# A change to a kernel

A Trainium2 kernel in raw Bass. Each change is traced through the code before it is run; then its result is given, and at the end why.

## The inputs

From the reference program:

~~~python
kernel_name = 'mk_decoder_preln_d2_seqx_r8_300c8e'
~~~

The reference program's inputs, by name, type and shape:

~~~text
x: float32 [4, 512, 128]
ctx_1024: float32 [4, 32, 128]
L0_attn_W_r: float32 [128, 128]
L0_attn_W_k: float32 [128, 128]
L0_attn_W_v: float32 [128, 128]
L0_attn_W_w: float32 [128, 128]
L0_attn_W_o: float32 [128, 128]
L0_attn_u: float32 [16, 8]
L0_attn_tm_r: float32 [128]
L0_attn_tm_k: float32 [128]
L0_attn_tm_v: float32 [128]
L0_attn_tm_w: float32 [128]
L0_attn_ln_w: float32 [8]
L0_attn_ln_b: float32 [8]
L0_xattn_Wq: float32 [128, 128]
L0_xattn_bq: float32 [128]
L0_xattn_Wk: float32 [128, 128]
L0_xattn_bk: float32 [128]
L0_ffn_wq: float32 [128, 128]
L0_ffn_wk: float32 [128, 128]
L0_ffn_wv: float32 [128, 128]
L0_ffn_wo: float32 [128, 128]
L0_ffn_w1: float32 [128, 512]
L0_ffn_w2: float32 [512, 128]
L0_ffn_w3: float32 [128, 512]
L0_ffn_attn_norm_w: float32 [128]
L0_ffn_ff_norm_w: float32 [128]
L0_ffn_moe_norm_w: float32 [128]
L0_ffn_router_w: float32 [128, 8]
L0_ffn_ew1: float32 [8, 128, 128]
L0_ffn_ew2: float32 [8, 128, 128]
L0_ffn_ew3: float32 [8, 128, 128]
L1_attn_W_qkv: float32 [128, 384]
L1_attn_b_qkv: float32 [384]
L1_attn_W_out: float32 [128, 128]
L1_attn_b_out: float32 [128]
L1_attn_rel_emb_k: float32 [129, 8]
L1_attn_rel_emb_v: float32 [129, 8]
L1_xattn_ln_l_w: float32 [128]
L1_xattn_ln_l_b: float32 [128]
L1_xattn_ln_c_w: float32 [128]
L1_xattn_ln_c_b: float32 [128]
L1_xattn_Wq: float32 [128, 1024]
L1_xattn_Wkv: float32 [128, 2048]
L1_xattn_Wo: float32 [1024, 128]
L1_xattn_bo: float32 [128]
L1_ffn_g_info: float32 [12, 2, 128]
L1_ffn_W_qkv: float32 [128, 384]
L1_ffn_W_proj: float32 [128, 128]
L1_ffn_b_proj: float32 [128]
~~~

## The kernel

This version passes the check below. Parts that the changes do not touch are left out, as marked.

~~~python
import concourse.bass as bass
from concourse import mybir
from contextlib import ExitStack, contextmanager
import numpy as np
B, T, D = 4, 512, 128
NT = B * T
H, HD = 16, 8
LC = 32
FF = 512
E, EH = 8, 128
XH, XD = 16, 64
REL = 64
# ... lines 13 to 21 left out
LOG_EXP = "natural_log_exp_and_others"
# ... lines 23 to 51 left out
    same = (head[:, None] == head[None, :]).astype(float)
# ... lines 53 to 79 left out
def semaphores(nc, tag):
    taken = []
    def sem(name):
        taken.append(nc.alloc_semaphore(f"{tag}_{name}"))
        return taken[-1]
    yield sem
    nc.clear_and_free_semaphores(taken)
    nc.all_engine_barrier()
# ... lines 88 to 90 left out
        def _(sp):
            sp.dma_start(g.x[:, :], ins["xT"]).then_inc(g.x_loaded, 16)
            sp.dma_start(g.const[:, :], ins["const"]).then_inc(g.const_loaded, 16)
            sp.dma_start(g.ctxT[:, :], ins["ctxT"]).then_inc(g.ctx_loaded, 16)
            sp.dma_start(g.ctx[:, :, :], ins["ctx"]).then_inc(g.ctx_loaded, 16)
            sp.dma_start(g.vec[:, :], ins["vec"]).then_inc(g.vec_loaded, 16)
            for n, (first, last) in enumerate(WEIGHT_GROUPS[:LAYER_0_GROUPS]):
                a, z = WEIGHT_COLS[first][0], sum(WEIGHT_COLS[last])
                sp.dma_start(g.weights[:, a:z], ins["weights"][:, a:z]).then_inc(g.weights_loaded[n], 16)
def load_layer_1(nc, g, ins):
    with nc.Block() as block:
        @block.sync
        def _(sp):
            for n in range(LAYER_0_GROUPS):
                sp.wait_ge(g.weights_loaded[n], 16)
            for n, (first, last) in list(enumerate(WEIGHT_GROUPS))[LAYER_0_GROUPS:]:
                a, z = WEIGHT_COLS[first][0], sum(WEIGHT_COLS[last])
                sp.dma_start(g.weights[:, a:z], ins["weights"][:, LAYER_WIDTH + a:LAYER_WIDTH + z])\
                    .then_inc(g.weights_loaded[n], 16)
def norm_stage(nc, g, tag, source, out, center, mean, chunks=B, width=T):
    with ExitStack() as ctx:
        sem = ctx.enter_context(semaphores(nc, tag))
        sq = ctx.enter_context(nc.sbuf_tensor(f"{tag}_sq", [D, chunks, width], fp32))
        sd = ctx.enter_context(nc.sbuf_tensor(f"{tag}_sd", [D, chunks, width], fp32))
        centered, squared, varied, rooted, logged, done = (
            sem(n) for n in ("centered", "squared", "varied", "rooted", "logged", "done"))
        with nc.Block() as block:
            @block.tensor
            def _(pe):
                pe.wait_ge(g.x_loaded, 16)
                pe.wait_ge(g.const_loaded, 16)
                pe.wait_ge(g.ctx_loaded, 32)
                for b in range(chunks):
                    nc.tensor.matmul(g.ps[:, b, 0:width], g.c(center), source(b), start=True, stop=True)\
                        .then_inc(centered, 1)
                for b in range(chunks):
                    pe.wait_ge(squared, b + 1)
                    nc.tensor.matmul(g.ps[:, B + b, 0:width], g.c(mean), sq[:, b, :], start=True, stop=True)\
                        .then_inc(varied, 1)
            @block.scalar
            def _(act):
                nc.scalar.preload_act_table_set(LOG_EXP)
                for b in range(chunks):
                    act.wait_ge(centered, b + 1)
                    nc.scalar.activation(sq[:, b, :], g.ps[:, b, 0:width], ACT.Square).then_inc(squared, 1)
                for b in range(chunks):
                    act.wait_ge(varied, b + 1)
                    nc.scalar.activation(sd[:, b, :], g.ps[:, B + b, 0:width], ACT.Ln, bias=g.eps[:, :])\
                        .then_inc(logged, 1)
                    act.wait_ge(logged, b + 1)
                    nc.scalar.activation(sd[:, b, :], sd[:, b, :], ACT.Exp, scale=-0.5).then_inc(rooted, 1)
            @block.vector
            def _(dve):
                for b in range(chunks):
                    dve.wait_ge(rooted, b + 1)
                    nc.vector.tensor_tensor(out(b), g.ps[:, b, 0:width], sd[:, b, :], ALU.mult).then_inc(done, 1)
def rwkv_stage(nc, g):
    with ExitStack() as ctx:
        sem = ctx.enter_context(semaphores(nc, "rw"))
        def sb(name, shape):
            return ctx.enter_context(nc.sbuf_tensor(f"rw_{name}", shape, fp32))
        xn = sb("xn", [D, B, T + 1])
# ... lines 153 to 157 left out
            def _(pool):
                nc.gpsimd.memset(xn[:, :, 0:1], 0.0).then_inc(zeroed, 1)
                nc.gpsimd.memset(g.eps[:, :], EPS).then_inc(zeroed, 1)
        norm_stage(nc, g, "rwln", lambda b: g.x[:, bass.ts(b, T)], lambda b: xn[:, b, 1:T + 1],
                   "center", "mean")
        NB = 4
# ... lines 164 to 179 left out
        sq, sd = sb("sq", [D, T]), sb("sd", [D, T])
        diffed, mixed, projected = sem("diffed"), sem("mixed"), sem("projected")
        evacuated, scaled, bonus_in, bonus, bonused = (
            sem(n) for n in ("evacuated", "scaled", "bonus_in", "bonus", "bonused"))
        vrepped, multiplied, scanned, read, summed, added, zero = (
            sem(n) for n in ("vrepped", "multiplied", "scanned", "read", "summed", "added", "zero"))
        centered, squared, averaged, logged, rooted, affine, gated, out_ready, added_x = (
            sem(n) for n in ("centered", "squared", "averaged", "logged", "rooted", "affine", "gated", "out_ready",
                             "added_x"))
        with nc.Block() as block:
# ... lines 190 to 222 left out
                def center(b):
                    pe.wait_ge(added, b + 1)
                    if b:
                        pe.wait_ge(affine, b)
                    else:
                        pe.wait_ge(bonused, B)
                    nc.tensor.matmul(g.ps[:, CENTER_BANK, :], g.c("hcenter"), o[:, b, :], start=True, stop=True)\
                        .then_inc(centered, 1)
                def mean(b):
                    pe.wait_ge(squared, b + 1)
                    if b:
                        pe.wait_ge(added_x, b)
                    nc.tensor.matmul(g.ps[:, MEAN_BANK, :], g.c("hmean"), sq[:, :], start=True, stop=True)\
                        .then_inc(averaged, 1)
# ... lines 237 to 302 left out
            def _(dve):
# ... lines 304 to 326 left out
                def add(b):
                    dve.wait_ge(summed, HD * (b + 1))
                    dve.wait_ge(bonused, b + 1)
                    nc.vector.tensor_tensor(o[:, b, :], g.ps[:, SUM_BANK + b % 2, :], vc[:, b, :], ALU.add)\
                        .then_inc(added, 1)
# ... lines 332 to 368 left out
def xattn_stage(nc, g):
    NTILE = NT // 128
    with ExitStack() as ctx:
        sem = ctx.enter_context(semaphores(nc, "xa"))
        def sb(name, shape):
            return ctx.enter_context(nc.sbuf_tensor(f"xa_{name}", shape, fp32))
        xn = sb("xn", [D, B, T])
# ... lines 376 to 380 left out
        k_proj, q_proj, k_ready, q_ready, scored, maxed, lowered, exped, totalled, inverted, normed = (
            sem(n) for n in ("k_proj", "q_proj", "k_ready", "q_ready", "scored", "maxed", "lowered", "exped",
                             "totalled", "inverted", "normed"))
        turned, pT_ready, attended, added = (sem(n) for n in ("turned", "pT_ready", "attended", "added"))
        scores = g.ps[:, 5, :].rearrange("p (n c) -> p n c", c=LC)
        with nc.Block() as block:
# ... lines 387 to 426 left out
            def _(dve):
# ... lines 428 to 430 left out
                nc.vector.tensor_tensor(p[:, :, :], scores, nmax[:, :].unsqueeze(2).broadcast_to([128, NTILE, LC]),
                                        ALU.add).then_inc(lowered, 1)
                dve.wait_ge(exped, 1)
                nc.vector.tensor_reduce(total[:, :], p[:, :, :], AX.X, ALU.add).then_inc(totalled, 1)
# ... lines 435 to 437 left out
                nc.vector.tensor_tensor(p[:, :, :], p[:, :, :],
                                        total[:, :].unsqueeze(2).broadcast_to([128, NTILE, LC]), ALU.mult)\
                    .then_inc(normed, 1)
                for b in range(B):
                    dve.wait_ge(attended, b + 1)
                    nc.vector.tensor_tensor(g.x[:, bass.ts(b, T)], g.ps[:, b, :], g.x[:, bass.ts(b, T)],
                                            ALU.add).then_inc(added, 1)
# ... lines 445 to 448 left out
UH = 8
# ... lines 450 to 456 stand in the diff
    S_GROUPS, ST_BANK, ST_BANKS, O_BANK = 2, 4, 3, 7
    S_LAG, V_LAG = 13, 3
    GATE_STEP, ROUTE_STEPS, LOGIT_STEP = 24, 8, 10
    def first_query(kt):
        return kt * 128 if causal else 0
    def keys_of(qt):
        return (qt + 1) * 128 if causal else T
# ... lines 464 to 469 left out
        return sum(has_queries(n) for n in range(p + 1))
    st_ring, st_slot, turn_slot = [], {}, {}
    for step in range(STEPS + S_LAG):
# ... lines 473 to 482 left out
    with ExitStack() as ctx:
        sem = ctx.enter_context(semaphores(nc, tag))
        def sb(name, shape, dt=fp32):
            return ctx.enter_context(nc.sbuf_tensor(f"{tag}_{name}", shape, dt))
# ... lines 487 to 491 left out
        with ExitStack() as inner:
            def isb(name, shape, dt=fp32):
                return inner.enter_context(nc.sbuf_tensor(f"{tag}_{name}", shape, dt))
# ... lines 495 to 503 left out
            projected, first, second, third, left, v_out = (
# ... lines 505 to 515 left out
            summed, densed, logged, inverted, divided, joined, made, taken = (
                sem(n) for n in ("summed", "densed", "logged", "inverted", "divided", "joined", "made", "taken"))
            ALL_STEPS = STEPS + S_LAG + V_LAG
# ... lines 519 to 522 left out
            with nc.Block() as block:
# ... lines 524 to 597 left out
                def _(pool):
# ... lines 599 to 605 left out
                    if front:
                        front.gpsimd(pool)
                    if causal:
                        for t in range(STEPS):
                            u, r = divmod(t, 8)
                            kt, pr = divmod(r, 2)
                            q0 = first_query(kt)
                            pool.wait_ge(exped, 2 * t + 2)
# ... lines 614 to 619 stand in the diff
                        for b in range(B):
                            for s, w in enumerate((wq, wk)):
                                if b >= 2:
                                    pe.wait_ge(left, 2 * (b - 2) + s + 1)
                                nc.tensor.matmul(g.ps[:, 2 * s + b % 2, :], w, xn[:, b, :], start=True, stop=True)\
# ... lines 625 to 663 left out
                    def mask_scores(step):
                        qt = step % 4
                        for par in range(2):
                            bank = 2 * (step % S_GROUPS) + par
# ... lines 668 to 729 left out
                    def output(b):
                        pe.wait_ge(joined, b + 1)
                        nc.tensor.matmul(g.ps[:, 2 * (b % 2), :], wo, o[:, b, :], start=True, stop=True)\
                            .then_inc(made, 1)
                    for step in range(ALL_STEPS):
# ... lines 735 to 745 left out
                        if front and step < S_LAG:
                            front.registers_pe(pe, step)
                        if gates and step < ROUTE_STEPS:
                            gates.route(pe, step)
                        if front and step == S_LAG - 1:
                            clear_output()
                        if step in OUT_STEP:
                            output(OUT_STEP[step])
                        if step in JOIN_STEP:
# ... lines 755 to 760 stand in the diff
                    output(B - 2)
                    join(B - 1)
                    output(B - 1)
                @block.scalar
                def _(act):
                    nc.scalar.preload_act_table_set(LOG_EXP)
                    def split():
                        for b in range(B):
                            for s in range(2):
                                act.wait_ge(projected, 3 * b + s + 1)
                                nc.scalar.activation(parts[:, b, s, 0, :], g.ps[:, 2 * s + b % 2, :], ACT.Identity,
                                                     scale=scale if s == 0 else 1.0).then_inc(first, 1)
# ... lines 773 to 815 left out
                    for step in range(ALL_STEPS):
# ... lines 817 to 819 left out
                        if 0 <= t < STEPS:
# ... lines 821 to 825 left out
                        if gates and step == GATE_STEP + 6:
                            gates.exp(act)
# ... lines 828 to 833 stand in the diff
                    act.wait_ge(joined, B - 2)
                    last = inverse[:, (B - 1) % 2, :]
                    nc.scalar.activation(last, g.ps[:, 2 * ((B - 1) % 2), :], ACT.Ln).then_inc(logged, 1)
                    act.wait_ge(logged, 1)
                    nc.scalar.activation(last, last, ACT.Exp, scale=-1.0).then_inc(inverted, 1)
                @block.vector
                def _(dve):
                    def split():
                        for b in range(B):
                            for s in range(2):
                                dve.wait_ge(first, 2 * b + s + 1)
# ... lines 845 to 890 left out
                    def add_out(b):
                        dve.wait_ge(made, b + 1)
                        take(b, g.ps[:, 2 * (b % 2), :]).then_inc(taken, 1)
                    for b in range(B):
                        if b < B - 1:
# ... lines 896 to 901 stand in the diff
                                                           inverse[:, b % 2, :], ALU.mult)
                        if patch is None:
                            quotient.then_inc(joined, 1)
                        else:
                            quotient.then_inc(divided, 1)
# ... lines 907 to 945 stand in the diff
        self.tiles = NT // 128
        self.p, self.hot1, self.hot2, self.rank = (
            sb(f"mo_{n}", [128, self.tiles, E]) for n in ("p", "hot1", "hot2", "rank"))
# ... lines 949 to 951 left out
        self.cleared, self.routed, self.copied, self.lowered, self.exped, self.step = (
# ... lines 953 to 982 left out
    def chain(self, dve):
# ... lines 984 to 994 left out
        for _ in range(7):
# ... lines 996 to 1005 left out
        for n, (rest, hot) in enumerate(((p, hot1), (hot2, hot2))):
# ... lines 1007 to 1023 left out
            if n == 0:
                nc.vector.scalar_tensor_tensor(out=hot2[:, :, :], in0=hot1[:, :, :], scalar=-2.0, in1=p[:, :, :],
                                               op0=ALU.mult, op1=ALU.add).then_inc(self.step, 1)
            else:
                nc.vector.tensor_tensor(hot1[:, :, :], hot1[:, :, :], hot2[:, :, :], ALU.add).then_inc(self.step, 1)
            yield
        dve.wait_ge(self.step, 16)
# ... lines 1031 to 1050 stand in the diff
            return ctx.enter_context(nc.sbuf_tensor(f"ex_{name}", shape, fp32))
# ... lines 1052 to 1060 stand in the diff
            def _(sp):
                for b in range(B):
                    if b >= 2:
                        sp.wait_ge(weighted, E * (b - 1))
                    sp.dma_start(gates[:, b % 2, :, :], gates_dram[:, b, :].partition_broadcast(128))\
                        .then_inc(gates_loaded[b % 2], 16)
            @block.tensor
            def _(pe):
                pe.wait_ge(g.weights_loaded[4], 16)
                def go_down(n):
                    b, i = divmod(n, NB)
# ... lines 1072 to 1124 stand in the diff
                        n = NB * b + ND + e
# ... lines 1126 to 1150 stand in the diff
    HG = XH // 4
    NP = 4
    CN, SC, TU, OUT = 4, 0, 2, 4
    TURN_LAG, OUT_LAG = 2, 3
    with ExitStack() as ctx:
        sem = ctx.enter_context(semaphores(nc, "la"))
        def sb(name, shape):
            return ctx.enter_context(nc.sbuf_tensor(f"la_{name}", shape, fp32))
        lat = sb("lat", [D, B, T])
        sq, sd = sb("sq", [D, B, T]), sb("sd", [D, B, T])
# ... lines 1161 to 1169 left out
        (centered, squared, varied, logged, rooted, scaled, lat_ready) = (
            sem(n) for n in ("centered", "squared", "varied", "logged", "rooted", "scaled", "lat_ready"))
        (k_made, k_copied, v_made, v_copied, a_made, a_copied, u_made, u_copied, scored, clipped,
         exped, totalled, inverted, normed, turned, pT_copied, made, added) = (sem(n) for n in (
# ... lines 1174 to 1176 left out
        with nc.Block() as block:
            @block.tensor
            def _(pe):
                nc.tensor.matmul(g.ps[:, CN, 0:B * LC], g.c("center"), g.ctxT[:, :], start=True, stop=True)\
                    .then_inc(c_centered, 1)
                for b in range(B):
                    nc.tensor.matmul(g.ps[:, b, :], g.c("center"), g.x[:, bass.ts(b, T)], start=True, stop=True)\
# ... lines 1184 to 1186 left out
                        nc.tensor.matmul(g.ps[:, CN, bass.ts(1, B * LC)], g.c("mean"), csq[:, :], start=True,
                                         stop=True).then_inc(c_varied, 1)
# ... lines 1189 to 1191 left out
                    nc.tensor.matmul(g.ps[:, B + b, :], g.c("mean"), sq[:, b, :], start=True, stop=True)\
# ... lines 1193 to 1261 left out
            def _(act):
# ... lines 1263 to 1284 left out
                for n in range(4):
                    act.wait_ge(a_made, n + 1)
                    of_parity = A[:, :, :].rearrange("p (i two) n -> p two i n", two=2)[:, n // 2, :, :]
                    nc.scalar.activation(of_parity[:, 4 * (n % 2):4 * (n % 2) + 4, :],
                                         g.ps[:, n, :].rearrange("p (i n) -> p i n", n=128), ACT.Identity,
                                         scale=XD ** -0.5).then_inc(a_copied, 1)
# ... lines 1291 to 1306 left out
            def _(dve):
# ... lines 1308 to 1337 left out
                def add(b):
                    dve.wait_ge(made, b + 1)
                    nc.vector.scalar_tensor_tensor(out=g.x[:, bass.ts(b, T)], in0=g.ps[:, OUT + b % 2, :],
                                                   scalar=g.v("bo"), in1=g.x[:, bass.ts(b, T)],
                                                   op0=ALU.add, op1=ALU.add).then_inc(added, 1)
# ... lines 1343 to 1352 left out
            def _(pool):
                for b in range(B):
                    pool.wait_ge(scaled, b + 1)
                    nc.gpsimd.tensor_scalar(lat[:, b, :], lat[:, b, :], g.v("ln_l_b"), None, ALU.add)\
                        .then_inc(lat_ready, 1)
                for n in range(NTILE):
                    pool.wait_ge(inverted, n + 1)
                    nc.gpsimd.tensor_tensor(p[:, n % NP, :, :], p[:, n % NP, :, :],
# ... lines 1361 to 1367 stand in the diff
    STEPS_B = T // SQ
    NSTEPS = B * STEPS_B
# ... lines 1370 to 1373 left out
    TAIL_LAG = STEPS_B + GS
    S_BANK, T_BANK, T_BANKS, V_BANK = 0, 4, 3, 7
    with ExitStack() as ctx:
        sem = ctx.enter_context(semaphores(nc, "re"))
        def sb(name, shape, dt=fp32):
            return ctx.enter_context(nc.sbuf_tensor(f"re_{name}", shape, dt))
        o_dram = nc.dram_tensor("re_o_scratch", [B, T // QG, 128, HD], fp32, kind="Internal").ap()
        q_dram = nc.dram_tensor("re_q_scratch", [NT, D], fp32, kind="Internal").ap()
# ... lines 1382 to 1388 stand in the diff
        q, k = sb("q", [D, B, T]), sb("k", [D, B, T])
        v9 = sb("v9", [128, B * QT, H, HD + 1])
        rel_k = sb("rel_k", [128, OCT, WIN])
        rel_v = sb("rel_v", [128, 256, HD])
# ... lines 1393 to 1399 stand in the diff
            sem(n) for n in ("projected", "copied", "scaled_bias", "swapped", "q_out", "bias_made",
                             "bias_added", "cleared"))
        qd = sb("qd", [128, 2, T // QG, H // 2])
        keys = sb("keys", [D, 2, 2, T])
        qbd = sb("qbd", [D, 2, SQ // 2, 4, 2])
# ... lines 1405 to 1411 stand in the diff
        o = sb("o", [128, 2, T // QG, HD])
# ... lines 1413 to 1416 left out
        (keys_set, keys_moved, qbd_ready, qrel_ready, far_ready, scored, maxed, exped, turned,
# ... lines 1418 to 1422 left out
        o_stored, ot_loaded, summed, logged, inverted, joined, divided, made, added = (
            sem(n) for n in ("o_stored", "ot_loaded", "summed", "logged", "inverted", "joined", "divided", "made",
# ... lines 1425 to 1428 left out
        ALL_STEPS = (B - 1) * STEPS_B + TAIL_LAG + 3
# ... lines 1430 to 1433 left out
        for step in range(ALL_STEPS):
# ... lines 1435 to 1439 left out
        def bank_of(*entry):
            return T_BANK + slot_of[entry] % T_BANKS
# ... lines 1442 to 1862 left out
class grouped_front:
    SCALE = HD ** -0.5
# ... lines 1865 to 1868 left out
        self.nc, self.g, self.xn, self.reg_o, self.rows_dram = nc, g, xn, reg_o, rows_dram
# ... lines 1870 to 1879 left out
        (self.centered, self.squared, self.varied, self.logged, self.rooted, self.normed) = (
            sem(f"x_{n}") for n in ("centered", "squared", "varied", "logged", "rooted", "normed"))
# ... lines 1882 to 1897 left out
        self.first, self.second, self.third, self.left, self.v_out = first, second, third, left, v_out
        self.root, self.q, self.k = pt[:, 0], pt[:, 1], pt[:, 2]
# ... lines 1900 to 1909 left out
            nc.tensor.matmul(g.ps[:, b, :], g.c("center"), g.x[:, bass.ts(b, T)], start=True, stop=True)\
# ... lines 1911 to 1915 left out
            nc.tensor.matmul(g.ps[:, 4 + b, :], g.c("mean"), self.nsq[:, b, :], start=True, stop=True)\
# ... lines 1917 to 1960 left out
        if step in self.TURN_STEP:
# ... lines 1962 to 1967 left out
        if step in self.VALUE_STEP:
# ... lines 1969 to 1989 left out
        def square(b):
            act.wait_ge(self.q_copied, b + 1)
            nc.scalar.activation(self.root[:, b, :], self.q[:, b, :], ACT.Square).then_inc(self.q_squared, 1)
# ... lines 1993 to 1995 left out
        def root(b):
            act.wait_ge(self.q_summed, b + 1)
            nc.scalar.activation(self.root[:, b, :], g.ps[:, b, :], ACT.Ln).then_inc(self.q_logged, 1)
            act.wait_ge(self.q_logged, b + 1)
            nc.scalar.activation(self.root[:, b, :], self.root[:, b, :], ACT.Exp, scale=-0.5)\
                .then_inc(self.q_rooted, 1)
# ... lines 2002 to 2038 left out
        if step in self.TURN_STEP:
# ... lines 2040 to 2043 left out
        if step in self.VALUE_STEP:
# ... lines 2045 to 2180 left out
def grouped_stage(nc, g):
    with ExitStack() as ctx:
        sem = ctx.enter_context(semaphores(nc, "gr"))
        def sb(name, shape, dt=fp32):
            return ctx.enter_context(nc.sbuf_tensor(f"gr_{name}", shape, dt))
        xn = sb("xn", [D, B, T])
        reg_o = sb("reg_o", [D, B, QG])
        rows_dram = nc.dram_tensor("gr_rows_scratch", [4, B, T], bf16, kind="Internal").ap()
        front = grouped_front(nc, g, xn, reg_o, rows_dram, sem, sb)
# ... lines 2190 to 2201 left out
        def _(dve):
            dve.wait_ge(g.const_loaded, 16)
            for to, name in ((g.ident_bf, "ident"), (g.lowered_bf, "lowered"), (g.loweredT_bf, "loweredT")):
                nc.vector.tensor_copy(to[:, :], g.c(name)).then_inc(g.cast, 1)
# ... lines 2206 to 2208 left out
        def _(sp):
            sp.wait_ge(g.x_loaded, 16)
            sp.wait_ge(g.const_loaded, 16)
            sp.wait_ge(g.vec_loaded, 16)
            for n in range(len(WEIGHT_GROUPS)):
                sp.wait_ge(g.weights_loaded[n], 16)
            sp.wait_ge(g.ctx_loaded, 32)
            sp.dma_start(out, g.x[:, :]).then_inc(g.stored, 16)
            sp.wait_ge(g.stored, 16)
def decoder_kernel(nc, ins, out):
    with ExitStack() as ctx:
        def sb(name, shape, dt=fp32):
            return ctx.enter_context(nc.sbuf_tensor(name, shape, dt))
        def sem(name):
            return ctx.enter_context(nc.semaphore(name))
# ... lines 2224 to 2227 left out
        g.eps = sb("eps", [D, 1])
        g.weights = sb("weights", [D, LAYER_WIDTH])
        g.ctxT = sb("ctxT", [D, B * LC])
        g.ctx = sb("ctx", [LC, B, D])
        g.ident_bf, g.lowered_bf, g.loweredT_bf = (sb(n, [D, D], bf16) for n in ("identb", "loweredb", "loweredTb"))
        g.ps = ctx.enter_context(nc.psum_tensor("ps", [D, 8, 512], fp32))
# ... lines 2234 to 2237 left out
        g.c = lambda n: g.const[:, CONST_COLS[n][0]:sum(CONST_COLS[n])]
        g.w = lambda n: g.weights[:, WEIGHT_COLS[n][0]:sum(WEIGHT_COLS[n])]
        g.v = lambda n: g.vec[:, VEC[n]:VEC[n] + 1]
        g.ones_dram, g.zeros_dram = ins["ones"], ins["zeros"]
        load_stage(nc, g, ins)
# ... lines 2243 to 2251 stand in the diff
def kernel(**inputs):
    import numpy as _np
# ... lines 2254 to 2265 left out
        _np.repeat(wvT.reshape(D, H, HD).transpose(0, 2, 1), HD, axis=2).reshape(D, HD * D),
# ... lines 2267 to 2297 left out
    ins = {}
    for n, a in arrays.items():
        arrays[n] = _np.ascontiguousarray(a)
        ins[n] = nc.dram_tensor(f"in_{n}", arrays[n].shape, _mybir.dt.from_np(arrays[n].dtype),
# ... lines 2302 to 2306 left out
~~~

## The check

Each version is built for the chip and then run in the instruction-level simulator with its race detector on. The run must end, and the outputs must be finite and agree with the reference within bounds. A version can fail by a data race, a semaphore race, a deadlock, NaN or inf, wrong values, a read of memory that it has not written, or a refusal by the build. The simulator fills memory that was never written with NaN and refuses most reads of bytes that still belong to an earlier tile.

## Change 1, to the kernel above

~~~diff
--- before.py
+++ after.py
@@ -450,7 +450,7 @@
 QUADS = B * H // 4
 STEPS = 8 * QUADS
 def attention_stage(nc, g, tag, xn, wq, wk, wv, group, scale, o, wo, take, patch=None, causal=False, classes=None,
-                    gates=None, front=None):
+                    gates=None, front=None, finish=None):
     KS = TERM_ROWS + (2 if classes else 0)
     KT = KS + 3
     NBUF, SLOTS = 4, 3
@@ -614,6 +614,8 @@
                             square = pt[:, (4 * u + kt) % SLOTS, 2 * pr:2 * pr + 2, q0:q0 + 128]
                             nc.gpsimd.affine_select(square, square, [[0, 2], [1, 128]], ALU.is_ge, 0.0, base=0,
                                                     channel_multiplier=-1).then_inc(selected, 1)
+                    if finish:
+                        finish.add(pool)
                 @block.tensor
                 def _(pe):
                     def project():
@@ -755,6 +757,9 @@
                             join(JOIN_STEP[step])
                         if gates and step == S_LAG - 1:
                             pe.wait_ge(gates.copied, 1)
+                    if finish:
+                        pe.wait_ge(exped, 2 * STEPS)
+                        finish.mean(pe)
                     if gates:
                         pe.wait_ge(exped, 2 * STEPS)
                         gates.turn(pe)
@@ -828,6 +833,11 @@
                         p = t - V_LAG
                         if p >= 0 and p % 8 == 7:
                             copy_output(p // 8)
+                        if finish and step == ALL_STEPS - 2:
+                            act.wait_ge(taken, 1)
+                            finish.square(act)
+                    if finish:
+                        finish.root(act)
                     if gates:
                         gates.copy(act)
                     act.wait_ge(summed, B)
@@ -896,6 +906,8 @@
                             invert(b)
                         if b >= 1:
                             add_out(b - 1)
+                        if finish and b == B - 1:
+                            finish.scale(dve)
                         dve.wait_ge(densed, b + 1)
                         dve.wait_ge(inverted, b + 1)
                         quotient = nc.vector.tensor_tensor(o[:, b, :], g.ps[:, 2 * (b % 2) + 1, :],
@@ -907,39 +919,34 @@
                             dve.wait_ge(divided, b + 1)
                             patch(b).then_inc(joined, 1)
                     add_out(B - 1)
-def rms_add_stage(nc, g, tag, weight, base, out, y):
-    with ExitStack() as ctx:
-        sem = ctx.enter_context(semaphores(nc, tag))
-        sq = ctx.enter_context(nc.sbuf_tensor(f"{tag}_sq", [D, B, T], fp32))
-        squared, averaged, logged, rooted, scaled, added = (
-            sem(n) for n in ("squared", "averaged", "logged", "rooted", "scaled", "added"))
-        with nc.Block() as block:
-            @block.tensor
-            def _(pe):
-                for b in range(B):
-                    pe.wait_ge(squared, b + 1)
-                    nc.tensor.matmul(g.ps[:, B + b, :], g.c("mean"), sq[:, b, :], start=True, stop=True)\
-                        .then_inc(averaged, 1)
-            @block.scalar
-            def _(act):
-                nc.scalar.preload_act_table_set(LOG_EXP)
-                for b in range(B):
-                    nc.scalar.activation(sq[:, b, :], y[:, b, :], ACT.Square).then_inc(squared, 1)
-                for b in range(B):
-                    act.wait_ge(averaged, b + 1)
-                    nc.scalar.activation(sq[:, b, :], g.ps[:, B + b, :], ACT.Ln, bias=g.eps[:, :])\
-                        .then_inc(logged, 1)
-                    act.wait_ge(logged, b + 1)
-                    nc.scalar.activation(sq[:, b, :], sq[:, b, :], ACT.Exp, scale=-0.5).then_inc(rooted, 1)
-            @block.vector
-            def _(dve):
-                for b in range(B):
-                    dve.wait_ge(rooted, b + 1)
-                    nc.vector.scalar_tensor_tensor(out=y[:, b, :], in0=y[:, b, :], scalar=g.v(weight),
-                                                   in1=sq[:, b, :], op0=ALU.mult, op1=ALU.mult).then_inc(scaled, 1)
-                for b in range(B):
-                    dve.wait_ge(scaled, b + 1)
-                    nc.vector.tensor_tensor(out(b), y[:, b, :], base(b), ALU.add).then_inc(added, 1)
+class first_residual:
+    BANK = 5
+    def __init__(self, nc, g, y, xn, h, sem, sb):
+        self.nc, self.g, self.y, self.xn, self.h = nc, g, y, xn, h
+        self.sq, self.sd = sb("dr_sq", [D, T]), sb("dr_sd", [D, T])
+        self.squared, self.averaged, self.logged, self.rooted, self.scaled, self.added = (
+            sem(n) for n in ("dr_squared", "dr_averaged", "dr_logged", "dr_rooted", "dr_scaled", "dr_added"))
+    def square(self, act):
+        self.nc.scalar.activation(self.sq[:, :], self.y[:, 0, :], ACT.Square).then_inc(self.squared, 1)
+    def mean(self, pe):
+        pe.wait_ge(self.squared, 1)
+        self.nc.tensor.matmul(self.g.ps[:, self.BANK, :], self.g.c("mean"), self.sq[:, :], start=True, stop=True)\
+            .then_inc(self.averaged, 1)
+    def root(self, act):
+        act.wait_ge(self.averaged, 1)
+        self.nc.scalar.activation(self.sd[:, :], self.g.ps[:, self.BANK, :], ACT.Ln, bias=self.g.eps[:, :])\
+            .then_inc(self.logged, 1)
+        act.wait_ge(self.logged, 1)
+        self.nc.scalar.activation(self.sd[:, :], self.sd[:, :], ACT.Exp, scale=-0.5).then_inc(self.rooted, 1)
+    def scale(self, dve):
+        dve.wait_ge(self.rooted, 1)
+        self.nc.vector.scalar_tensor_tensor(out=self.y[:, 0, :], in0=self.y[:, 0, :],
+                                            scalar=self.g.v("attn_norm_w"), in1=self.sd[:, :],
+                                            op0=ALU.mult, op1=ALU.mult).then_inc(self.scaled, 1)
+    def add(self, pool):
+        pool.wait_ge(self.scaled, 1)
+        self.nc.gpsimd.tensor_tensor(self.h[:, 0, :], self.y[:, 0, :], self.xn[:, 0, :], ALU.add)\
+            .then_inc(self.added, 1)
 class gate_programs:
     def __init__(self, nc, g, xn, gates_dram, sem, sb):
         self.nc, self.g, self.xn, self.gates_dram = nc, g, xn, gates_dram
@@ -1031,20 +1038,38 @@
         dve.wait_ge(self.cleared, 1)
         nc.vector.tensor_tensor(self.kept[:, :, 0:E], p[:, :, :], hot1[:, :, :], ALU.mult).then_inc(self.chosen, 1)
         yield
-def ffn_attention(nc, g, xn, h, gates_dram):
+def ffn_attention(nc, g, xn, h, y, gates_dram):
     with ExitStack() as ctx:
         sem = ctx.enter_context(semaphores(nc, "mo"))
         def sb(name, shape):
             return ctx.enter_context(nc.sbuf_tensor(name, shape, fp32))
-        y = sb("dr_y", [D, B, T])
         gates = gate_programs(nc, g, xn, gates_dram, sem, sb)
+        finish = first_residual(nc, g, y, xn, h, sem, sb)
         attention_stage(nc, g, "da", xn, g.w("fq"), g.w("fk"), g.w("fv"), 2, HD ** -0.5, h, g.w("fo"),
-                        lambda b, made: nc.vector.tensor_copy(y[:, b, :], made), causal=True, gates=gates)
-        rms_add_stage(nc, g, "dr", "attn_norm_w", lambda b: xn[:, b, :], lambda b: h[:, b, :], y)
-def experts_stage(nc, g, xn, h, yd, ym, gates_dram):
+                        lambda b, made: nc.vector.tensor_copy(y[:, b, :], made), causal=True, gates=gates,
+                        finish=finish)
+def experts_stage(nc, g, xn, h, y, gates_dram):
     BLOCKS = [("dense", f) for f in range(FF // 128)] + [("expert", e) for e in range(E)]
     NB = len(BLOCKS)
     ND = FF // 128
+    DENSE_BANK, EXPERT_BANK = 4, 5
+    SESSION = [[("dr", 1), ("dr", 2), ("dr", 3)], [("rd", 0), ("rm", 0)], [("rd", 1), ("rm", 1), ("ln", 0)],
+               [("rd", 2), ("rm", 2), ("ln", 1)], [("rd", 3), ("ln", 2), ("rm", 3), ("ln", 3)]]
+    NORMS = [e for session in SESSION for e in session]
+    norm_no = {e: n for n, e in enumerate(NORMS)}
+    SQUARES = [("dr", 1), ("dr", 2), ("dr", 3), ("rd", 0), ("rm", 0), ("rd", 1), ("ln", 0), ("rm", 1), ("rd", 2),
+               ("ln", 1), ("rm", 2), ("rd", 3), ("ln", 2), ("rm", 3), ("ln", 3)]
+    square_no = {e: n for n, e in enumerate(SQUARES)}
+    SUMS = [("x", 0), ("x", 1), ("x", 2), ("x", 3), ("rd", 0), ("rm", 0), ("rd", 1), ("rm", 1), ("rd", 2), ("rm", 2),
+            ("rd", 3)]
+    sum_no = {e: n for n, e in enumerate(SUMS)}
+    def buffer_of(e):
+        return e[1] - 1 if e[0] == "dr" else ("rd", "rm", "ln").index(e[0])
+    def bank_of(e):
+        return 7 if e in (("dr", 2), ("rd", 3)) or e[0] == "rm" else 6
+    def before(e, of):
+        same = [n for n in range(norm_no[e]) if of(NORMS[n]) == of(e)]
+        return same[-1] + 1 if same else 0
     with ExitStack() as ctx:
         sem = ctx.enter_context(semaphores(nc, "ex"))
         def sb(name, shape):
@@ -1052,9 +1077,14 @@
         gates = sb("gates", [128, 2, E, T])
         s = sb("s", [128, 2, T])
         u = sb("u", [128, 3, T])
-        up, activated, gated, weighted, dense_done, expert_done, out_copied = (
-            sem(n) for n in ("up", "activated", "gated", "weighted", "dense_done", "expert_done", "out_copied"))
-        down = sem("down")
+        yd, ym = sb("yd", [D, 2, T]), sb("ym", [D, T])
+        sq, sd = sb("sq", [D, 3, T]), sb("sd", [D, 3, T])
+        up, activated, gated, weighted, down = (
+            sem(n) for n in ("up", "activated", "gated", "weighted", "down"))
+        yd_copied, ym_copied, squared, averaged, logged, rooted, scaled, centered, center_copied, h_made, x_summed, \
+            last_added = (sem(n) for n in (
+                "yd_copied", "ym_copied", "squared", "averaged", "logged", "rooted", "scaled", "centered",
+                "center_copied", "h_made", "x_summed", "last_added"))
         gates_loaded = [sem(f"gates_loaded_{n}") for n in range(2)]
         with nc.Block() as block:
             @block.sync
@@ -1072,53 +1102,202 @@
                     kind, f = BLOCKS[i]
                     if kind == "dense":
                         pe.wait_ge(gated, n + 1)
-                        w, bank, first, last_f = g.w("w2")[:, bass.ts(f, D)], 4 + b % 2, 0, ND - 1
+                        w, bank, last_f = g.w("w2")[:, bass.ts(f, D)], DENSE_BANK, ND - 1
+                        if f == 0 and b >= 1:
+                            pe.wait_ge(squared, square_no["rd", b - 1] + 1)
                     else:
                         pe.wait_ge(weighted, E * b + f + 1)
-                        w, bank, first, last_f = g.w("ew2")[:, bass.ts(f, D)], 6 + b % 2, 0, E - 1
-                    if f == 0 and b >= 2:
-                        pe.wait_ge(out_copied, 2 * (b - 1))
-                    nc.tensor.matmul(g.ps[:, bank, :], w, u[:, n % 3, :], start=f == first, stop=f == last_f)\
+                        w, bank, last_f = g.w("ew2")[:, bass.ts(f, D)], EXPERT_BANK, E - 1
+                        if f == 0 and b >= 1:
+                            pe.wait_ge(squared, square_no["rm", b - 1] + 1)
+                    nc.tensor.matmul(g.ps[:, bank, :], w, u[:, n % 3, :], start=f == 0, stop=f == last_f)\
                         .then_inc(down, 1)
+                def center(b, bank):
+                    if b == B - 1:
+                        pe.wait_ge(last_added, 1)
+                    else:
+                        pe.wait_ge(x_summed, sum_no["rm", b] + 1)
+                    pe.wait_ge(logged, before(("ln", b), lambda e: bank_of(e)))
+                    nc.tensor.matmul(g.ps[:, bank, :], g.c("center"), g.x[:, bass.ts(b, T)], start=True, stop=True)\
+                        .then_inc(centered, 1)
+                def mean(e):
+                    pe.wait_ge(squared, square_no[e] + 1)
+                    pe.wait_ge(logged, before(e, bank_of))
+                    if e[0] == "ln" and e[1] < B - 1:
+                        pe.wait_ge(center_copied, e[1] + 1)
+                    if e[0] == "rd" and 1 <= e[1] < B - 1:
+                        pe.wait_ge(center_copied, e[1])
+                    nc.tensor.matmul(g.ps[:, bank_of(e), :], g.c("mean"), sq[:, buffer_of(e), :], start=True,
+                                     stop=True).then_inc(averaged, 1)
                 for n in range(B * NB):
                     b, i = divmod(n, NB)
                     kind, f = BLOCKS[i]
                     x, w1, w3 = (h, "w1", "w3") if kind == "dense" else (xn, "ew1", "ew3")
+                    if i == 0 and b >= 1:
+                        pe.wait_ge(h_made, b)
                     for m, w in enumerate((w1, w3)):
                         if n >= 2:
                             pe.wait_ge(activated if m == 0 else gated, n - 1)
-                        last = nc.tensor.matmul(g.ps[:, 2 * m + n % 2, :], g.w(w)[:, bass.ts(f, 128)], x[:, b, :],
-                                                start=True, stop=True).then_inc(up, 1)
+                        nc.tensor.matmul(g.ps[:, 2 * m + n % 2, :], g.w(w)[:, bass.ts(f, 128)], x[:, b, :],
+                                         start=True, stop=True).then_inc(up, 1)
+                    if i == 5 and len(SESSION[b]) == 3:
+                        mean(SESSION[b][2])
                     if n >= 2:
                         go_down(n - 2)
+                    if i == 0 and b >= 2:
+                        center(b - 2, 6)
+                    if i == 3:
+                        mean(SESSION[b][0])
+                        mean(SESSION[b][1])
+                    if b == B - 1:
+                        if i == 9:
+                            center(B - 2, 6)
+                        if i == 10:
+                            mean(("rd", B - 1))
+                        if i == 11:
+                            mean(("ln", B - 2))
                 go_down(B * NB - 2)
                 go_down(B * NB - 1)
+                mean(("rm", B - 1))
+                pe.wait_ge(squared, square_no["rd", B - 1] + 1)
+                center(B - 1, DENSE_BANK)
+                mean(("ln", B - 1))
             @block.scalar
             def _(act):
+                def square(e, source):
+                    same = [n for n in range(square_no[e]) if buffer_of(SQUARES[n]) == buffer_of(e)]
+                    if same:
+                        act.wait_ge(averaged, norm_no[SQUARES[same[-1]]] + 1)
+                    nc.scalar.activation(sq[:, buffer_of(e), :], source, ACT.Square).then_inc(squared, 1)
+                def square_center(b, bank):
+                    act.wait_ge(centered, b + 1)
+                    square(("ln", b), g.ps[:, bank, :])
+                def log(e):
+                    act.wait_ge(averaged, norm_no[e] + 1)
+                    act.wait_ge(scaled, before(e, buffer_of))
+                    nc.scalar.activation(sd[:, buffer_of(e), :], g.ps[:, bank_of(e), :], ACT.Ln, bias=g.eps[:, :])\
+                        .then_inc(logged, 1)
+                def root(e):
+                    act.wait_ge(logged, norm_no[e] + 1)
+                    nc.scalar.activation(sd[:, buffer_of(e), :], sd[:, buffer_of(e), :], ACT.Exp, scale=-0.5)\
+                        .then_inc(rooted, 1)
+                def copy_dense(b):
+                    act.wait_ge(down, NB * b + ND)
+                    if b >= 2:
+                        act.wait_ge(x_summed, sum_no["rd", b - 2] + 1)
+                    nc.scalar.activation(yd[:, b % 2, :], g.ps[:, DENSE_BANK, :], ACT.Identity).then_inc(yd_copied, 1)
+                def copy_expert(b):
+                    act.wait_ge(down, NB * (b + 1))
+                    if b >= 1:
+                        act.wait_ge(x_summed, sum_no["rm", b - 1] + 1)
+                    nc.scalar.activation(ym[:, :], g.ps[:, EXPERT_BANK, :], ACT.Identity).then_inc(ym_copied, 1)
                 for n in range(B * NB):
+                    b, i = divmod(n, NB)
                     act.wait_ge(up, 2 * n + 1)
                     if n >= 2:
                         act.wait_ge(gated, n - 1)
                     nc.scalar.activation(s[:, n % 2, :], g.ps[:, n % 2, :], ACT.Silu).then_inc(activated, 1)
+                    if b == 0 and i < 3:
+                        square(("dr", i + 1), y[:, i + 1, :])
+                    if b >= 2 and i == 1:
+                        square_center(b - 2, 6)
+                    if b >= 1 and i == 2:
+                        copy_expert(b - 1)
+                        square(("rm", b - 1), g.ps[:, EXPERT_BANK, :])
+                    if i == 4:
+                        nc.scalar.preload_act_table_set(LOG_EXP)
+                        log(SESSION[b][0])
+                        log(SESSION[b][1])
+                        root(SESSION[b][0])
+                        root(SESSION[b][1])
+                        if len(SESSION[b]) == 3:
+                            log(SESSION[b][2])
+                            root(SESSION[b][2])
+                    if i == 8:
+                        copy_dense(b)
+                    if i == 9:
+                        square(("rd", b), g.ps[:, DENSE_BANK, :])
+                    if b == B - 1 and i == 10:
+                        square_center(B - 2, 6)
+                nc.scalar.preload_act_table_set(LOG_EXP)
+                log(("rd", B - 1))
+                root(("rd", B - 1))
+                log(("ln", B - 2))
+                root(("ln", B - 2))
+                act.wait_ge(down, NB * B)
+                square(("rm", B - 1), g.ps[:, EXPERT_BANK, :])
+                log(("rm", B - 1))
+                root(("rm", B - 1))
+                square_center(B - 1, DENSE_BANK)
+                log(("ln", B - 1))
+                root(("ln", B - 1))
             @block.vector
             def _(dve):
-                def copy_out(b):
-                    dve.wait_ge(down, NB * b + ND)
-                    nc.vector.tensor_copy(yd[:, b, :], g.ps[:, 4 + b % 2, :]).then_inc(out_copied, 1)
-                    dve.wait_ge(down, NB * (b + 1))
-                    nc.vector.tensor_copy(ym[:, b, :], g.ps[:, 6 + b % 2, :]).then_inc(out_copied, 1)
+                def scale(e, source, out, weight):
+                    dve.wait_ge(rooted, norm_no[e] + 1)
+                    nc.vector.scalar_tensor_tensor(out=out, in0=source, scalar=g.v(weight), in1=sd[:, buffer_of(e), :],
+                                                   op0=ALU.mult, op1=ALU.mult).then_inc(scaled, 1)
+                def scale_attention(b):
+                    scale(("dr", b), y[:, b, :], y[:, b, :], "attn_norm_w")
+                def scale_dense(b):
+                    dve.wait_ge(yd_copied, b + 1)
+                    scale(("rd", b), yd[:, b % 2, :], yd[:, b % 2, :], "ff_norm_w")
+                def scale_expert(b):
+                    dve.wait_ge(ym_copied, b + 1)
+                    scale(("rm", b), ym[:, :], ym[:, :], "moe_norm_w")
+                def copy_center(b):
+                    dve.wait_ge(squared, square_no["ln", b] + 1)
+                    nc.vector.tensor_copy(y[:, b, :], g.ps[:, 6, :]).then_inc(center_copied, 1)
+                def scale_center(b):
+                    dve.wait_ge(rooted, norm_no["ln", b] + 1)
+                    dve.wait_ge(center_copied, b + 1)
+                    nc.vector.tensor_tensor(y[:, b, :], y[:, b, :], sd[:, buffer_of(("ln", b)), :], ALU.mult)\
+                        .then_inc(scaled, 1)
                 for n in range(B * NB):
+                    b, i = divmod(n, NB)
                     dve.wait_ge(up, 2 * n + 2)
                     dve.wait_ge(activated, n + 1)
                     if n >= 3:
                         dve.wait_ge(down, n - 2)
                     nc.vector.tensor_tensor(u[:, n % 3, :], g.ps[:, 2 + n % 2, :], s[:, n % 2, :], ALU.mult)\
                         .then_inc(gated, 1)
-                    if n % NB == 4 and n > NB:
-                        copy_out(n // NB - 1)
-                copy_out(B - 1)
+                    if b >= 2 and i == 2:
+                        dve.wait_ge(h_made, B - 1)
+                        copy_center(b - 2)
+                    if b == 0 and 6 <= i < 9:
+                        scale_attention(i - 5)
+                    if b >= 1 and i == 6:
+                        scale_dense(b - 1)
+                    if b >= 1 and i == 7:
+                        scale_expert(b - 1)
+                    if b >= 2 and i == 8:
+                        scale_center(b - 2)
+                    if b == B - 1 and i == 11:
+                        copy_center(B - 2)
+                scale_dense(B - 1)
+                scale_center(B - 2)
+                scale(("rm", B - 1), g.ps[:, EXPERT_BANK, :], ym[:, :], "moe_norm_w")
+                dve.wait_ge(x_summed, sum_no["rd", B - 1] + 1)
+                dve.wait_ge(scaled, norm_no["rm", B - 1] + 1)
+                last = g.x[:, bass.ts(B - 1, T)]
+                nc.vector.tensor_tensor(last, ym[:, :], last, ALU.add).then_inc(last_added, 1)
+                dve.wait_ge(rooted, norm_no["ln", B - 1] + 1)
+                nc.vector.tensor_tensor(y[:, B - 1, :], g.ps[:, DENSE_BANK, :], sd[:, buffer_of(("ln", B - 1)), :],
+                                        ALU.mult).then_inc(scaled, 1)
             @block.gpsimd
             def _(pool):
+                def add_to_x(e, term):
+                    b = e[1]
+                    if e[0] == "rd":
+                        pool.wait_ge(x_summed, sum_no["x", b] + 1)
+                    if e[0] == "rm":
+                        pool.wait_ge(x_summed, sum_no["rd", b] + 1)
+                    nc.gpsimd.tensor_tensor(g.x[:, bass.ts(b, T)], term, g.x[:, bass.ts(b, T)], ALU.add)\
+                        .then_inc(x_summed, 1)
+                def make_h(b):
+                    pool.wait_ge(scaled, norm_no["dr", b] + 1)
+                    nc.gpsimd.tensor_tensor(h[:, b, :], y[:, b, :], xn[:, b, :], ALU.add).then_inc(h_made, 1)
+                add_to_x(("x", 0), h[:, 0, :])
                 for b in range(B):
                     pool.wait_ge(gates_loaded[b % 2], 16 * (b // 2 + 1))
                     for e in range(E):
@@ -1126,25 +1305,27 @@
                         pool.wait_ge(gated, n + 1)
                         nc.gpsimd.tensor_tensor(u[:, n % 3, :], u[:, n % 3, :], gates[:, b % 2, e, :], ALU.mult)\
                             .then_inc(weighted, 1)
-def ffn_stage(nc, g):
+                        if b == 0 and 2 <= e < 5:
+                            make_h(e - 1)
+                        if b == 0 and 5 <= e < 8:
+                            pool.wait_ge(h_made, e - 4)
+                            add_to_x(("x", e - 4), h[:, e - 4, :])
+                        if b >= 1 and e == 4:
+                            pool.wait_ge(scaled, norm_no["rd", b - 1] + 1)
+                            add_to_x(("rd", b - 1), yd[:, (b - 1) % 2, :])
+                        if b >= 1 and e == 5:
+                            pool.wait_ge(scaled, norm_no["rm", b - 1] + 1)
+                            add_to_x(("rm", b - 1), ym[:, :])
+                pool.wait_ge(scaled, norm_no["rd", B - 1] + 1)
+                add_to_x(("rd", B - 1), yd[:, (B - 1) % 2, :])
+def ffn_stage(nc, g, y):
     with ExitStack() as ctx:
         xn = ctx.enter_context(nc.sbuf_tensor("ff_xn", [D, B, T], fp32))
         norm_stage(nc, g, "ffln", lambda b: g.x[:, bass.ts(b, T)], lambda b: xn[:, b, :], "center", "mean")
         h = ctx.enter_context(nc.sbuf_tensor("ff_h", [D, B, T], fp32))
         gates_dram = nc.dram_tensor("gates_scratch", [E, B, T], fp32, kind="Internal").ap()
-        ffn_attention(nc, g, xn, h, gates_dram)
-        sem = ctx.enter_context(semaphores(nc, "ff"))
-        yd, ym = (ctx.enter_context(nc.sbuf_tensor(n, [D, B, T], fp32)) for n in ("ff_yd", "ff_ym"))
-        experts_stage(nc, g, xn, h, yd, ym, gates_dram)
-        rms_add_stage(nc, g, "rd", "ff_norm_w", lambda b: h[:, b, :], lambda b: h[:, b, :], yd)
-        rms_add_stage(nc, g, "rm", "moe_norm_w", lambda b: h[:, b, :], lambda b: h[:, b, :], ym)
-        added = sem("added")
-        with nc.Block() as block:
-            @block.vector
-            def _(dve):
-                for b in range(B):
-                    nc.vector.tensor_tensor(g.x[:, bass.ts(b, T)], h[:, b, :], g.x[:, bass.ts(b, T)], ALU.add)\
-                        .then_inc(added, 1)
+        ffn_attention(nc, g, xn, h, y, gates_dram)
+        experts_stage(nc, g, xn, h, y, gates_dram)
 def latent_stage(nc, g):
     NTILE = NT // 128
     NCH = XH * XD // 128
@@ -1361,7 +1542,7 @@
                                             total[:, n % NP, :].unsqueeze(2).broadcast_to([128, XH, LC]), ALU.mult)\
                         .then_inc(normed, 1)
 QG = 8
-def relative_stage(nc, g, ins):
+def relative_stage(nc, g, ins, xn):
     WIN = 2 * REL + QG
     SQ = 32
     OCT = SQ // QG
@@ -1382,7 +1563,6 @@
         pT_all = sb("pT", [128, 2, GS * QT * OCT * QG // 2 * 2 * H])
         pT = pT_all[:, :, :].rearrange("p g (s t o c n) -> p g s t o c n", s=GS, t=QT, o=OCT, c=QG // 2)
         late = pT_all[:, 1, :]
-        xn = late[:, 0:B * T].rearrange("p (b t) -> p b t", b=B)
         q_tok = late[:, B * T:2 * B * T].rearrange("p (b t c) -> p b t c", b=B, t=QT)
         zero = late[:, 2 * B * T:2 * B * T + T]
         raw = late[:, 2 * B * T + T:2 * B * T + T + WIN]
@@ -1393,7 +1573,6 @@
         ends = sb("ends", [128, 2, HD + 1])
         b_made = sb("b_made", [D, 1])
         bq = sb("bq", [D, 1])
-        norm_stage(nc, g, "reln", lambda b: g.x[:, bass.ts(b, T)], lambda b: xn[:, b, :], "center", "mean")
         k_table, v_table, ends_loaded, q_stored, set_up, less = (
             sem(n) for n in ("k_table", "v_table", "ends_loaded", "q_stored", "set_up", "less"))
         projected, copied, scaled_bias, swapped, q_out, bias_made, bias_added, cleared = (
@@ -1405,7 +1584,7 @@
         qrel = sb("qrel", [128, 2, 2, OCT, QG // 2, 4, 2])
         v_far = sb("v_far", [128, 2, 2, QT, H, HD + 1])
         nmax = sb("nmax", [128, 2, 4])
-        p = sb("p", [128, 4, T])
+        p = xn
         picked = sb("picked", [128, OCT, 2, HD])
         near = sb("near", [128, 2, 2 * HD * OCT])
         near_out_read = sem("near_out_read")
@@ -2243,9 +2422,11 @@
         rwkv_stage(nc, g)
         xattn_stage(nc, g)
         bf_constants(nc, g)
-        ffn_stage(nc, g)
-        load_layer_1(nc, g, ins)
-        relative_stage(nc, g, ins)
+        with ExitStack() as inner:
+            normed = inner.enter_context(nc.sbuf_tensor("normed", [D, B, T], fp32))
+            ffn_stage(nc, g, normed)
+            load_layer_1(nc, g, ins)
+            relative_stage(nc, g, ins, normed)
         latent_stage(nc, g)
         grouped_stage(nc, g)
         store_stage(nc, g, out)
~~~

### Trace

1. Hunks in order.
- `attention_stage` gains `finish`. Hooks go on pool (`add`), PE (`mean` after `exped` reaches `2 * STEPS`), ACT (`square`, `root`) and DVE (`scale` at b = 3).
- `rms_add_stage` is replaced by `first_residual`: PSUM bank 5, buffers `dr_sq` and `dr_sd`, six `dr_` semaphores, batch 0 only.
- `ffn_attention` takes `y` from outside.
- `experts_stage` gains the tables `SESSION`, `NORMS`, `SQUARES`, `SUMS`, with banks 4 (dense), 5 (expert), 6 and 7 (norms). It gains `yd`, `ym`, `sq`, `sd` and twelve new semaphores.
- PE gains `center` and `mean`; ACT, DVE and pool gain the matching halves.
- `ffn_stage` drops the two later norm stages and the final add.
- `relative_stage` takes `xn`, drops its own norm, and sets `p = xn`.
- `decoder_kernel` allocates `normed` around both stages.

2. `first_residual`. ACT waits `taken` ≥ 1, so `y[:, 0, :]` has been copied before `square` reads it. PE waits `squared`, ACT waits `averaged`, DVE waits `rooted`, pool waits `scaled`. Could `scale` at b = 3 starve PE? `add_out(2)` ahead of it needs `made` ≥ 3, which comes from `output(B - 2)`. PE issues that after `finish.mean`, and `mean` needs only `exped` and `squared`. ACT's `square` needs `taken` ≥ 1, from `add_out(0)` in DVE's b = 1 trip. The printed lines form no cycle. The lines that show who last used bank 5 in the attention are left out.

3. Operand legality. Every pool operand (`h`, `y`, `xn`, `yd`, `ym`, `g.x`) is SBUF, so the Trainium skill's PSUM page, which bars GpSimd from PSUM, is kept. Each added DVE instruction has at most one PSUM tensor input, for example `scale(("rm", B - 1), g.ps[:, EXPERT_BANK, :], ym[:, :], ...)` with `sd` in SBUF. That page's limit on PSUM inputs is kept.

4. Indices of `NORMS`: dr1 0, dr2 1, dr3 2, rd0 3, rm0 4, rd1 5, rm1 6, ln0 7, rd2 8, rm2 9, ln1 10, rd3 11, ln2 12, rm3 13, ln3 14. PE's `mean` order is: b = 0, i = 3 dr1 and dr2, i = 5 dr3; b = 1, i = 3 rd0 and rm0; b = 2, i = 3 rd1 and rm1, i = 5 ln0; b = 3 rd2, rm2, ln1, then rd3, ln2; then rm3, ln3. This equals the table. ACT's `log` order and DVE's `scale` order follow the same sequence, so the counts agree.

5. `SQUARES`: ACT issues dr1 to dr3, rd0 (i = 9), rm0 (b = 1, i = 2), rd1, ln0 (b = 2, i = 1), rm1, rd2, ln1, rm2, rd3, ln2, rm3, ln3. This equals the table. `SUMS`: pool issues x0 to x3, rd0, rm0, rd1, rm1, rd2, rm2, rd3, also equal.

6. First trips, b = 0. At n = 3 PE means dr1 (bank 6) and dr2 (bank 7), with `squared` ≥ 1 and 2 already due from ACT's n = 0 and 1. At n = 5 PE means dr3 after `logged` ≥ 1. ACT's n = 4 logs dr1 and dr2, then waits `averaged` ≥ 3. PE at n = 5 needs `activated` ≥ 4 and `gated` ≥ 4, both from n ≤ 3, so it reaches the mean. Block 0 goes through.

7. Block b = 1. `SESSION[1]` is rd0, rm0. ACT at i = 2 copies and squares rm0 after `down` ≥ 12, which PE issues at n = 13. PE at i = 3 means rd0 and rm0, and ACT at i = 4 logs both. `logged` then stands at 5: dr1, dr2, dr3, rd0, rm0. ACT performs no further `log` until i = 4 of block 2.

8. Block b = 2, i = 0, n = 24. After `go_down(22)` PE runs `center(0, 6)`. Its first wait is `pe.wait_ge(x_summed, sum_no["rm", b] + 1)` = 6. Pool's block 1, e = 5 step meets it, once DVE has scaled rm0 at i = 7 of block 1. That wait closes.

9. The next wait there is `pe.wait_ge(logged, before(("ln", b), lambda e: bank_of(e)))`. Which value does it take for b = 0? `before` collects n in `range(norm_no[e])` = 0..6 whose bank equals that of ln0. `bank_of` gives 7 for dr2, rd3 and every rm, and 6 otherwise. The bank 6 entries are dr1 (0), dr3 (2), rd0 (3) and rd1 (5). `same[-1] + 1` is 6, so PE waits for `logged` ≥ 6.

10. Who supplies the sixth `logged`? It is `log(("rd", 1))`, run by ACT at b = 2, i = 4, which first waits `averaged` ≥ `norm_no["rd", 1] + 1` = 6. The sixth `averaged` is `mean(SESSION[2][0])`, which PE issues at `if i == 3` of block 2, three trips after the blocked `center(0, 6)`. PE runs its stream in program order, so the mean cannot be issued. ACT's i = 4 needs in addition `up` ≥ 57 (n = 28), likewise from PE.

11. Could another increment meet the count? `logged` is incremented only in `log`, by ACT, and ACT's five earlier logs are the only ones before this point. No other semaphore releases the wait. The cycle is PE `center(0)` → `logged` 6 → ACT `log(rd1)` → `averaged` 6 → PE `mean(rd1)` → PE `center(0)`. It does not depend on timing.

12. Is the intended order really center before rd1's mean? `mean` has `if e[0] == "rd" and 1 <= e[1] < B - 1: pe.wait_ge(center_copied, e[1])`, so rd1's mean waits for the copy of center 0. That agrees with the issue order, while the value from step 9 demands the reverse. `center(1)` repeats the pattern: `before(ln1)` ends at rd2 (8), asking for 9, while 8 logs exist at block 3, i = 0.

13. Remaining places. For `center(2)` at i = 9 the last bank 6 entry is ln1 (10), so 11 is met, since rd3 uses bank 7. DVE's last write to `ym` follows pool's read for rm2 through `x_summed` ≥ 10, `center(2)`, `square_center` and `copy_center(2)`. `copy_center(b)` overwrites `y[:, b, :]` only after `h_made` ≥ 3. The `p = xn` reuse in `relative_stage` depends on lines that are left out, and that stage comes after the stall.

14. The forecast is a hang. The wait in `center(0, 6)` asks for a sixth `logged` that depends on a later PE instruction, and this holds on every schedule. Nothing in the printed lines before it is shown to fail. The unseen users of bank 5 in the attention stage leave a small chance of an earlier race. The run is expected to stop in the experts stage at block 2.

Verdict before the run: it deadlocks (chance of passing: 3 in 100).

### Result

The version deadlocked.

~~~text
DeadlockException: Deadlock detected!
simulate(): machine quiescent with 34 timeline(s) still parked — deadlock:
  core 0 I-5686: parked on SemWait { wait: SyncWait { sync_type: semaphore, id: 123, ant_name: Some("ex_logged"), wait_mode: sem_ge_imm, wait_value: Some(6), wait_reg: None }, receive_overhead_ns: 29 }
  core 0 I-5997: parked on SemWait { wait: SyncWait { sync_type: semaphore, id: 114, ant_name: Some("ex_up"), wait_mode: sem_ge_imm, wait_value: Some(51), wait_reg: None }, receive_overhead_ns: 4 }
  core 0 I-6266: parked on SemWait { wait: SyncWait { sync_type: semaphore, id: 114, ant_name: Some("ex_up"), wait_mode: sem_ge_imm, wait_value: Some(52), wait_reg: None }, receive_overhead_ns: 11 }
  core 0 I-6452: parked on SemWait { wait: SyncWait { sync_type: semaphore, id: 116, ant_name: Some("ex_gated"), wait_mode: sem_ge_imm, wait_value: Some(29), wait_reg: None }, receive_overhead_ns: 35 }
[cut]
~~~

## Trying a fix

Steps 9 to 12 found it: `ex_logged` 6 is the wait in `center(0, 6)`, which `before` counts in norm order, not PE order. The repair can count the last bank 6 `mean` issued earlier: rd0 (4), then ln0 (8), ln1 (11), ln2 (13). This also mends `center(1, 6)`.

~~~diff
--- before.py
+++ after.py
@@ -1118,5 +1118,5 @@
                     else:
                         pe.wait_ge(x_summed, sum_no["rm", b] + 1)
-                    pe.wait_ge(logged, before(("ln", b), lambda e: bank_of(e)))
+                    pe.wait_ge(logged, norm_no[("ln", b - 1) if b else ("rd", 0)] + 1)
                     nc.tensor.matmul(g.ps[:, bank, :], g.c("center"), g.x[:, bass.ts(b, T)], start=True, stop=True)\
                         .then_inc(centered, 1)
~~~

Each count now belongs to a `mean` that PE issues before the `center`, so ACT can supply it. The matmul still follows the last bank 6 read: `mean` of ln waits for `center_copied`, and its log comes later. Centers 2 and 3 keep 11 and 13. The later waits trace through without a cycle. The remaining risk is a race the stall hid, likely in `relative_stage`, where `p = xn` rests on left-out lines. Chance of passing: 88 in 100.

The patched version passed the check.

The pass confirms that the stall is gone and that the simulator accepts the rest, including the `p = xn` reuse that the forecast left open on left-out lines; the patched version was not run on a chip. The try's words "in norm order, not PE order" need care: `NORMS` does follow the order in which PE issues the means (step 4). The fault is that `before` counts up to the place of ln0's mean, while `center(0, 6)` is issued ahead of rd1's mean. The patch cures the fault and gives up no part of the change. For `center(3)`, which writes `DENSE_BANK`, the kept wait for 13 adds nothing: `last_added` already comes after the fourteenth `rooted`.

## Why change 1 failed

The rule comes from the code: a wait must not depend, directly or through another engine, on an instruction queued behind it on its own engine. Before the change, the separate `reln` norm stage made its centers at the head of its block's PE stream, behind load waits alone, and its means went to other banks. A chip would hang too (not run): the Trainium skill's page on debugging hangs lists unsatisfiable semaphore waits as a cause.

The trace in hindsight. The forecast was right. Steps 9 and 10 decided it, and step 12's second instance, in `center(1)`, is recounted correctly: the patched version waits there for 8, the logs up to ln0. Steps 2 and 13 left bank 5 and `p = xn` open on left-out lines. The failing run got past the attention stage, and the patched version, which differs in one line, shows that the simulator accepts both. This says nothing about a chip.

To carry over. When a wait count is computed from a table in one order, but the waiting instruction is issued at another point of its queue, count the increments that can exist there, and check that none of them depends on a later instruction of that queue.
